# A change to a kernel

A Trainium2 kernel in Tile for eight cores. Each change is traced through the code before it is run; then its result is given, and at the end why.

## The inputs

From the reference program:

~~~python
kernel_name = 'mk_macaron_d1_jaxref_r4_24a286'
~~~

The reference program's inputs, by name, type and shape, before any split over the cores:

~~~text
L0_attn_x: bfloat16 [2, 2048, 256]
L0_attn_Wq: bfloat16 [256, 256]
L0_attn_bq: bfloat16 [256]
L0_attn_Wk: bfloat16 [256, 256]
L0_attn_bk: bfloat16 [256]
L0_attn_Wv: bfloat16 [256, 256]
L0_attn_bv: bfloat16 [256]
L0_attn_Wo: bfloat16 [256, 256]
L0_attn_bo: bfloat16 [256]
L0_ffn_gate_w: bfloat16 [16, 256]
L0_ffn_Wg: bfloat16 [16, 512, 256]
L0_ffn_Wu: bfloat16 [16, 512, 256]
L0_ffn_Wd: bfloat16 [16, 256, 512]
L0_ffn_Ws_g: bfloat16 [512, 256]
L0_ffn_Ws_u: bfloat16 [512, 256]
L0_ffn_Ws_d: bfloat16 [256, 512]
~~~

## The kernel

This version passes the check below. Parts that the changes do not touch are left out, as marked.

~~~python
import numpy as np
import ml_dtypes
import concourse.bass as bass
from concourse import mybir
from concourse.libnrt import (
    PhysicalAddress,
    get_dma_mask_from_physical,
    logical_to_physical_core_id,
)
from concourse.kernels.custom_comms.operand import DstId, remote_transfer
BF = mybir.dt.bfloat16
F32 = mybir.dt.float32
I32 = mybir.dt.int32
U32 = mybir.dt.uint32
U16 = mybir.dt.uint16
I16 = mybir.dt.int16
F16 = mybir.dt.float16
A = mybir.AluOpType
ACTF = mybir.ActivationFunctionType
AX = mybir.AxisListType
PSUM = bass.MemoryType.PSUM
P = 128
NT = 16
D = 256
FF = 512
T = 16
STEPS = (2048, 128, 8, 1, 16)
EPS = 1e-5
G4 = ("core_b", "hbm")
SAFE = 64.0
def input_shard_spec():
    return {
        "L0_attn_x": ("core_a", None, None),
        "L0_attn_Wq": (G4, None),
        "L0_attn_Wk": (G4, None),
        "L0_attn_Wv": (G4, None),
        "L0_attn_bq": (G4,),
        "L0_attn_bk": (G4,),
        "L0_ffn_Wg": (G4, None, None),
        "L0_ffn_Wu": (G4, None, None),
        "L0_ffn_Wd": (G4, None, None),
    }
def _consts():
# ... lines 44 to 50 left out
    f["iota16"] = np.tile(np.arange(16, dtype=np.float32), (P, 1))
# ... lines 52 to 56 left out
    f["onesb"] = ob
    f["ident"] = np.eye(P, dtype=np.float32)
    sel = np.zeros((P, P), np.float32)
    for m in range(P):
# ... lines 61 to 97 left out
    tok = np.tile(np.arange(16)[None, :] * P + p[:, None], (1, 4))
    row, exp = np.arange(P) // 4, np.arange(P) % 4
    same = (exp[:, None] == exp[None, 0:64]).astype(np.float32)
    above = same * (row[:, None] == row[None, 0:64] + 1)
# ... lines 102 to 104 left out
def _pack(d, np_dt):
    off, cols, c = {}, [], 0
    for k, v in d.items():
        off[k] = (c, v.shape[1])
        cols.append(v)
        c += v.shape[1]
    return off, np.concatenate(cols, 1).astype(np_dt), c
NODE = 128
NOSYNC = mybir.DependencyInfo(mybir.DependencyClass.NoSync, mybir.DependencyReason.SCHED_ONLY)
SYNC = mybir.DependencyInfo(mybir.DependencyClass.Sync, mybir.DependencyReason.DATA)
def _phys(lg, node_id):
    return logical_to_physical_core_id(lg, node_id, trn_type="TRN2")
def exchange(tc, sends, outs, expect, after=(), to=None):
    nc = tc.nc
    with tc.collective(
        replica_groups=[list(range(8))], shared_outs=outs, sems=len(outs), alternate_barrier_sems=True
    ) as cc:
        same = [_phys(l, 0) for l in range(NODE)] == [_phys(l, 1) for l in range(NODE)]
        for arm in tc.SwitchCoreId([mybir.EngineType.Pool], n=NODE if same else 4 * NODE):
            nid = arm.node_id_4 & 1
            ps = arm.pa.phys
            lg = next(l for l in range(NODE) if _phys(l, nid) == ps)
            me = lg % 8
            for i, piece in enumerate(sends(me)):
                taken = 0
                trs = []
                for dst_rank, dst, src, n in piece:
                    pd = _phys(lg - me + dst_rank, nid)
                    free = get_dma_mask_from_physical(ps, pd) & ~taken
                    mine = [e for e in range(16) if free >> e & 1][:n]
                    assert len(mine) == n, (ps, pd, bin(free))
                    m = sum(1 << e for e in mine)
                    taken |= m
                    pa = PhysicalAddress.from_phys(pd)
                    trs.append(
                        remote_transfer(
                            dst_ids=[DstId(rid=pa.rid, pnc=pa.pnc)],
                            dma_engine_mask=m,
                            remote_sem=cc.sems[i].sem,
                            src=src,
                            dst=dst,
                        )
                    )
                if trs:
                    sent = cc.remote_dma_fused(trs)
                    for d in after:
                        tc.add_manual_dep(sent.ins, d.name, SYNC, reason="sends what these accumulate")
                else:
                    cc.wait_entry_barrier(synchronizes=[])
            if to is not None and me == to:
                for i, o in enumerate(outs):
                    cc.wait_inc(cc.sems[i], expect, acquire=[o])
        if to is None:
            for i, o in enumerate(outs):
                cc.wait_inc(cc.sems[i], expect, acquire=[o])
def kernel(tc, ins, outs):
    nc = tc.nc
    V, S, G, PE, SP = nc.vector, nc.scalar, nc.gpsimd, nc.tensor, nc.sync
# ... lines 163 to 179 left out
    with es:
        cst = es.enter_context(tc.tile_pool(name="cst", bufs=1))
        pers = es.enter_context(tc.tile_pool(name="pers", bufs=1))
        x_sb = pers.tile([P, NT, D], BF, name="x_sb", tag="rec")
        xv = x.rearrange("(j p) d -> p j d", p=P)
        idb = cst.tile([P, P], BF, name="idb")
        SP.dma_start(out=idb[:], in_=idram[:])
        g_sb = cst.tile([16, D], BF, name="g_sb")
        S.dma_start(out=g_sb[:], in_=ins["L0_ffn_gate_w"][:])
        SP.dma_start(out=x_sb[:, 0:4], in_=xv[:, 0:4])
        S.dma_start(out=x_sb[:, 4:8], in_=xv[:, 4:8])
        SP.dma_start(out=x_sb[:, 8:12], in_=xv[:, 8:12])
        xload = S.dma_start(out=x_sb[:, 12:16], in_=xv[:, 12:16]).ins
        cb = cst.tile([P, bn], BF, name="cb")
        cf = cst.tile([P, fn], F32, name="cf")
        x_own = pers.tile([P, 4, D], BF, name="x_own")
        SP.dma_start(
            out=x_own[:],
            in_=x[bass.ds(own * 512, 512), :].rearrange("(a p) d -> p a d", p=P),
        )
        ch = cst.tile([P, hn], F16, name="ch")
        def F(k):
            o, n = foff[k]
            return cf[:, o : o + n]
        def B(k):
            o, n = boff[k]
            return cb[:, o : o + n]
        def H(k):
            o, n = hoff[k]
            return ch[:, o : o + n]
        ident = idb[:]
        iox = cst.tile([P, 2, 16, 32], I16, name="iox")
        thr16 = cst.tile([P, len(STEPS), T, 4], I16, name="thr16")
        mhalf = cst.tile([P, 4], F32, name="mhalf")
        G.memset(mhalf[:], -0.5)
        ones = cst.tile([P, P], BF, name="ones")
        V.memset(ones[:], 1.0)
        zero512 = cst.tile([P, 512], BF, name="zero512")
        V.memset(zero512[:], 0.0)
        rank_read = cst.tile([P, 1], BF, name="rank_read")
        V.tensor_copy(out=rank_read[:], in_=ones[:, bass.ds(own_v, 1)])
        wT = es.enter_context(tc.tile_pool(name="wT", bufs=1))
        sm = es.enter_context(tc.tile_pool(name="sm", bufs=2))
        work = es.enter_context(tc.tile_pool(name="work", bufs=2))
        wes = contextlib.ExitStack()
        wst = wes.enter_context(tc.tile_pool(name="wst", bufs=2))
        for o_, i_ in ((cf, fdram), (ch, hdram), (cb, bdram)):
            SP.dma_start(out=o_[:], in_=i_[:])
        def load(eng, out, in_):
            d = eng.dma_start(out=out, in_=in_)
            tc.add_manual_dep(d.ins, xload.name, SYNC, reason="the token rows come first")
        wgT = wT.tile([P, 4, 2, FF], BF, name="wgT")
        wuT = wT.tile([P, 4, 2, FF], BF, name="wuT")
        wdT = wT.tile([P, 4, 4, D], BF, name="wdT")
        wsgT = wT.tile([P, 2, FF], BF, name="wsgT")
        wsuT = wT.tile([P, 2, FF], BF, name="wsuT")
        wsdT = wT.tile([P, 4, D], BF, name="wsdT")
        def load_t(out, in_):
            d = SP.dma_start_transpose(out=out, in_=in_)
            tc.add_manual_dep(d.ins, xload.name, SYNC, reason="the token rows come first")
# ... lines 240 to 246 left out
        tab = [nc.dram_tensor(f"tab{i}", [2048, 264], U16) for i in range(2)]
        accd = [nc.dram_tensor(f"accd{i}", [2048, D], BF) for i in range(2)]
        zero = cst.tile([P, D], BF, name="zero")
        G.memset(zero[:], 0.0)
        wqkT = wT.tile([P, 2, 2, P], BF, name="wqkT")
        wvT = wT.tile([P, 2, 64], BF, name="wvT")
        woT = wT.tile([P, 4, D + 32], BF, name="woT")
        bqk_pad = wT.tile([P, 2], F32, name="bqk_pad")
        btot = wT.tile([1, D], BF, name="btot")
        gT = wT.tile([P, 2, 16], BF, name="gT")
        gTf = wT.tile([P, 2, 16], F32, name="gTf")
        gs = wT.tile([P, 16], F32, name="gs")
        def chain(after, inst):
            if after is not None:
                tc.add_manual_dep(inst.ins, after.name, NOSYNC, reason="the engine takes the work in this order")
            return inst.ins
        def ln_stats(src, n):
            st = sm.tile([P, n, 6], F32, name=f"st{n}")
            mv = sm.tile([P, n, 2], F32, name=f"mv{n}")
            sd = sm.tile([P, n], F32, name=f"sd{n}")
            r = sm.tile([P, n], F32, name=f"rstd{n}")
            q = 4 if n == NT else 2
            for j in range(n):
                V.bn_stats(out=st[:, j], in_=src[:, j])
                stats_done = V.bn_aggr(out=mv[:, j], in_=st[:, j]).ins
                if j % q == q - 1:
                    c = slice(j + 1 - q, j + 1)
                    i_ = G.tensor_scalar(out=sd[:, c], in0=mv[:, c, 1], scalar1=EPS, scalar2=None, op0=A.add)
                    if j >= q:
                        tc.add_manual_dep(i_.ins, powed.name, NOSYNC, reason="one after the other")
                    powed = G.tensor_tensor(out=r[:, c], in0=sd[:, c], in1=mhalf[:, 0:q], op=A.pow).ins
            return mv, r, stats_done, powed
        def neg_mean(mv, r, n, after):
            nm = sm.tile([P, n], F32, name=f"nm{n}")
            chain(after, V.scalar_tensor_tensor(out=nm[:], in0=mv[:, :, 0], scalar=-1.0, in1=r[:], op0=A.mult, op1=A.mult))
            return nm
        def warm(ps, n, after, **kw):
            t = ps.tile([P, 3, 512] if kw["tag"] == "S" else [P, 1, 512], F32, name="warm", **kw)[:, 0]
            for _ in range(n):
                after = chain(after, PE.matmul(t, ones[:], zero512[:], start=True, stop=True, skip_group_check=True))
            return after
        def transpose_w2(ps, src, dst, eng, after=None):
            t = ps.tile([P, 2, FF], BF, tag="tr", bufs=2, name="trt")
            for kd in range(2):
                for f in range(4):
                    after = chain(after, PE.transpose(t[:, kd, f * P : f * P + P], src[:, f, kd * P : kd * P + P], ident))
            eng(dst, t[:])
            return after
        def transpose_wd(ps, src, dst, eng, after=None):
            t = ps.tile([P, 4, D], BF, tag="tr", bufs=2, name="trt")
            for f in range(4):
                for kd in range(2):
                    after = chain(after, PE.transpose(t[:, f, kd * P : kd * P + P], src[:, kd, f * P : f * P + P], ident))
            eng(dst, t[:])
            return after
        def softmax16(lg, raw, mean, g_sum, rs, n):
            bc = lambda t: t.unsqueeze(2).to_broadcast([P, n, 16])
            V.tensor_tensor(out=lg, in0=bc(mean), in1=g_sum.unsqueeze(1).to_broadcast([P, n, 16]), op=A.mult)
            V.tensor_tensor(out=lg, in0=raw, in1=lg, op=A.subtract)
            mx = sm.tile([P, n], F32, name=f"mx{n}")
# ... lines 307 to 310 left out
            sm_ = sm.tile([P, n], F32, name=f"sum{n}")
# ... lines 312 to 314 left out
        def topk(ps, sc, between):
            TH = lambda step: thr16[:, STEPS.index(step)]
            small = lambda name, dt=I16: sm.tile([P, NT, 4], dt, name=name)
            nbc = lambda n: n.unsqueeze(1).to_broadcast([P, NT, 4])
            key = small("key")
            V.tensor_scalar(out=key[:], in0=sc, scalar1=32768.0, scalar2=32767.0, op0=A.mult, op1=A.min)
            mm = None
            def count(k, hi, hstep, lo, lstep, TL, mm):
                ch = work.tile([P, NT, T, 4], BF, name="ch")
                cl = work.tile([P, NT, TL, 4], BF, name=f"cl{TL}")
                at_ = ps.tile([64, TL, 4], F32, tag="e", bufs=2, name="at_")
                v = None
                for j0, j1 in ((0, 10), (10, NT)):
                    v = chain(v, V.tensor_tensor(
                        out=ch[:, j0:j1], in0=hi[:, j0:j1].unsqueeze(2).to_broadcast([P, j1 - j0, T, 4]),
                        in1=TH(hstep).unsqueeze(1).to_broadcast([P, j1 - j0, T, 4]), op=A.is_ge,
# ... lines 331 to 333 left out
                for j0, j1 in ((0, 10), (10, NT)):
                    v = chain(v, V.tensor_tensor(
                        out=cl[:, j0:j1], in0=lo[:, j0:j1].unsqueeze(2).to_broadcast([P, j1 - j0, TL, 4]),
                        in1=TH(lstep)[:, 0:TL].unsqueeze(1).to_broadcast([P, j1 - j0, TL, 4]), op=A.is_ge,
                    ))
                    for j in range(j0, j1):
                        mm = chain(mm, PE.matmul(
                            at_[:].rearrange("p t e -> p (t e)"), ch[:, j].rearrange("p t e -> p (t e)"),
                            cl[:, j].rearrange("p t e -> p (t e)"), start=(j == 0), stop=(j == NT - 1),
                        ))
                ats = sm.tile([64, TL, 4], F16, name=f"ats{TL}")
# ... lines 345 to 347 left out
                cnt = ps.tile([64, TL, 4], F32, tag="e", bufs=2, name="cnt")
                mm = chain(mm, PE.matmul(cnt[:], H("here")[0:64], ats[:], start=True, stop=False))
                mm = chain(mm, PE.matmul(
                    cnt[:], H("above")[0:64], ats[:, 0:1].to_broadcast([64, TL, 4]), start=False, stop=True
                ))
                ind = sm.tile([64, TL, 4], F16, name=f"ind{TL}")
                tot = sm.tile([64, 1], F16, name="tot")
# ... lines 355 to 358 left out
                n = ps.tile([P, 4], F32, tag="e", bufs=2, name="n")
                mm = chain(mm, PE.matmul(n[:], tot[:].to_broadcast([64, P]), H("exp")[0:64], start=True, stop=True))
                return n[:], between(k, mm, v)
            nib = small("nib")
            V.tensor_scalar(out=nib[:], in0=key[:], scalar1=15 * 128, scalar2=None, op0=A.bitwise_and)
# ... lines 364 to 370 left out
            def low(step, src, dst):
                def f(v):
                    return dst, chain(v, V.tensor_scalar(out=dst[:], in0=src[:], scalar1=step, scalar2=None, op0=A.bitwise_and))
                return f
            fine1 = small("fine1", F32)
# ... lines 376 to 382 left out
            M = sm.tile([P, 4, 2, NT], BF, name="M")
# ... lines 384 to 388 left out
            run = sm.tile([P, P], BF, name="run")
            V.tensor_tensor_scan(out=run[:], data0=F("half"), data1=mf, initial=0.0, op0=A.mult, op1=A.add)
            cs = ps.tile([P, P], F32, tag="e", bufs=2, name="cs")
            PE.matmul(cs[:], B("trim1"), mf, start=True, stop=False)
            mm = PE.matmul(cs[:], ones[:], run[:], start=False, stop=True).ins
            rank = sm.tile([P, 4, 2, NT], F32, name="rank")
            V.tensor_tensor(out=rank[:].rearrange("p e c j -> p (e c j)"), in0=cs[:], in1=mf, op=A.mult)
            pos = sm.tile([P, 4, NT], I16, name="pos")
            V.scalar_tensor_tensor(out=pos[:], in0=rank[:, :, 0], scalar=-1.0, in1=rank[:, :, 1], op0=A.add, op1=A.add)
            return pos, mm
        def route(ps, pos, e0):
            pf = pos[:, e0 : e0 + 2].rearrange("p e j -> p (e j)")
            dig = sm.tile([P, 2, 32], I16, name="dig")
            for i, m in enumerate((-16, 15)):
                V.tensor_scalar(out=dig[:, i], in0=pf, scalar1=m, scalar2=None, op0=A.bitwise_and)
            hot = work.tile([P, 2, 16, 32], F16, name="hot", bufs=2)
# ... lines 405 to 408 left out
            Bl = work.tile([P, 16, 32], F16, name="Bl", bufs=2)
# ... lines 410 to 412 left out
            t16 = ps.tile([16, 2, 16], F32, tag="e", bufs=2, name="t16")
# ... lines 414 to 417 left out
            t16s = sm.tile([16, 32], F16, name="t16s")
            V.tensor_copy(out=t16s[:], in_=t16[:].rearrange("p a b -> p (a b)"))
            sp = ps.tile([P, 2, 32], F32, tag="e", bufs=2, name="sp")
            for k in range(2):
                spread = PE.matmul(sp[:, k], H("spread")[0:16, k * P : k * P + P], t16s[:], start=True, stop=True)
            pr = sm.tile([P, 4, 16], F32, name="pr")
# ... lines 424 to 427 left out
            idx = sm.tile([P, 2, 2], I32, name="idx", bufs=4)
            with nc.allow_low_precision("a sum with one nonzero term"):
                last = V.tensor_reduce(out=idx[:].rearrange("p k e -> p (k e)"), in_=pr[:], axis=AX.X, op=A.add)
            return idx, last.ins, spread.ins
        def ffn(ps, stage, sc, xs, xo, base, done, between=None, idle=None, nwarm=0):
            def glu_half(xT, wg, wu, n, h, f0, after):
                step = 512 // n
                gp = ps.tile([P, step, n], F32, tag="g", bufs=2, name="gp")
                up = ps.tile([P, step, n], F32, tag="u", bufs=2, name="up")
                for w, o in ((wg, gp), (wu, up)):
                    for f in range(step):
                        for kd in range(2):
                            after = chain(after, PE.matmul(
                                o[:, f], w[:, kd, (f0 + f) * P : (f0 + f + 1) * P], xT[:, kd], start=(kd == 0), stop=(kd == 1),
                            ))
                ga = work.tile([P, step, n], BF, name="ga", bufs=3)
# ... lines 444 to 446 left out
            hs = work.tile([P, 4, 512], BF, name="hs", bufs=1)
            half = []
            def shared_piece(i, after):
                f0 = i // 2
                if i % 2 == 0:
                    half[:] = [
                        ps.tile([P, 512], F32, tag="g", bufs=2, name="gp"), ps.tile([P, 512], F32, tag="u", bufs=2, name="up")
                    ]
                for kd in range(2):
                    after = chain(after, PE.matmul(
                        half[i % 2][:], (wsgT, wsuT)[i % 2][:, kd, f0 * P : f0 * P + P], xs[:, kd], start=(kd == 0), stop=(kd == 1),
                    ))
                if i % 2:
                    ga = work.tile([P, 2, 256], BF, name="ga", bufs=3)
# ... lines 461 to 465 left out
            def shared_mult(after):
                while late:
                    f0, gv, up = late.pop()
                    chain(after, V.scalar_tensor_tensor(out=hs[:, f0], in0=gv, scalar=0.5, in1=up[:], op0=A.mult, op1=A.mult))
            if between is None:
                def between(k, after, compared):
                    shared_mult(compared)
                    for i in (2 * k, 2 * k + 1):
                        after = shared_piece(i, after)
                    return warm(ps, 1, after, tag="tr", bufs=2)
            pos, sorted_ = topk(ps, sc, between)
            mm = sorted_
            shared_mult(mm)
            xg = []
            idxs = []
            for e0 in (0, 2):
                idx, routed, PE_last = route(ps, pos, e0)
                idxs += [idx[:, :, 0:1], idx[:, :, 1:2]]
                for e in range(2):
                    for k in range(2):
                        t = work.tile([P, 264], U16, name="xg", bufs=8)
# ... lines 487 to 496 left out
            else:
                mm = warm(ps, 14, PE_last, tag="g", bufs=2)
            def rows(e, mm, dv):
                tp = ps.tile([P, 2, 256], BF, tag="tr", bufs=2, name="tp")
                for kd in range(2):
                    for k in range(2):
                        mm = chain(
                            mm, PE.transpose(tp[:, kd, k * P : k * P + P], xg[2 * e + k][:, kd * P : kd * P + P].bitcast(BF), ident)
                        )
                xgT = work.tile([P, 2, 256], BF, name="xgT")
                return mm, chain(dv, V.tensor_copy(out=xgT[:], in_=tp[:])), xgT
            scat = []
            def down(e, h, mm):
                o = [ps.tile([P, D], F32, tag="e", bufs=2, name="eop") for _ in range(2)]
                for k in range(2):
                    for f in range(4):
                        mm = chain(mm, PE.matmul(o[k][:], h[:, f, k * P : k * P + P], wdT[:, e, f], start=(f == 0), stop=(f == 3)))
                for k in range(2):
                    w = xg[2 * e + k][:, 256:264].bitcast(F32)[:, e : e + 1]
                    eo = work.tile([P, D], BF, name="eo", bufs=4)
# ... lines 517 to 523 left out
                    for o_ in scat[2 * e - 2 : 2 * e] if e else []:
                        tc.add_manual_dep(sd, o_.name, SYNC, reason="accumulates after the previous expert")
# ... lines 526 to 528 left out
            for e in range(4):
                h = work.tile([P, 4, 256], BF, name="he", bufs=2)
# ... lines 531 to 540 left out
                elif e < 3:
                    tc.add_manual_dep(dv2, dv.name, NOSYNC, reason="the next rows are ready sooner")
# ... lines 543 to 545 left out
            acc = pers.tile([P, 4, D], F32, name="acc")
            for a2 in range(2):
                o = ps.tile([P, 2, D], F32, tag="e", bufs=2, name="so")
                for a in range(2):
                    for f in range(4):
                        last = PE.matmul(
                            o[:, a], hs[:, f, (2 * a2 + a) * P : (2 * a2 + a + 1) * P], wsdT[:, f],
                            start=(f == 0), stop=(f == 3),
                        ).ins
                V.tensor_tensor(out=acc[:, 2 * a2 : 2 * a2 + 2], in0=o[:], in1=base[:, 2 * a2 : 2 * a2 + 2], op=A.add)
            last = idle(last) or last
            if nwarm:
                warm(ps, nwarm, last, tag="g", bufs=2)
            rec = pers.tile([P, 2, 4, 2, D], BF, name="rec", tag="rec")
            def sends(me):
                b0 = me - me % 4
                return [
                    [
                        (
                            b0 + w, rec[:, a2, me % 4],
                            accd[stage][512 * w + 256 * a2 : 512 * w + 256 * a2 + 256, :].rearrange("(a p) d -> p a d", p=P), 4,
                        )
                        for w in range(4)
                    ]
                    for a2 in range(2)
                ]
            exchange(tc, sends, [rec[:, 0], rec[:, 1]], 16, scat[-2:])
            for a2 in range(2):
                o = ps.tile([P, 2, D], F32, tag="e", bufs=2, name="rs")
                for s in range(4):
                    PE.matmul(
                        o[:].rearrange("p a d -> p (a d)"), ident,
                        rec[:, a2, s].rearrange("p a d -> p (a d)"),
                        start=(s == 0), stop=(s == 3),
                    )
                done(a2, o[:], acc[:, 2 * a2 : 2 * a2 + 2])
        with tc.tile_pool(name="ps1", bufs=1, space=PSUM) as ps, tc.tile_pool(name="f1", bufs=1) as f1:
            warm(ps, 7, None, tag="g", bufs=2)
            g0 = ps.tile([P, 2, 16], BF, tag="tr", bufs=2, name="g0")
            for kd in range(2):
                PE.transpose(g0[:, kd], g_sb[:, kd * P : kd * P + P], ident[0:16, 0:16])
            S.copy(out=gT[:], in_=g0[:])
            S.copy(out=gTf[:], in_=g0[:])
            g1 = ps.tile([P, 16], F32, tag="e", bufs=2, name="g1")
            for kd in range(2):
                PE.matmul(g1[:], ones[:], gT[:, kd], start=(kd == 0), stop=(kd == 1))
            S.copy(out=gs[:], in_=g1[:])
            raw = ps.tile([P, NT, 16], F32, tag="e", bufs=2, name="raw")
            for q in range(4):
                t = ps.tile([P, 2, 512], BF, tag="tr", bufs=2, name="xt")
                for kd in range(2):
                    for j in range(4):
                        PE.transpose(t[:, kd, j * P : j * P + P], x_sb[:, 4 * q + j, kd * P : kd * P + P], ident)
                xT = work.tile([P, 2, 512], BF, name="xT")
                S.copy(out=xT[:], in_=t[:])
                for j in range(4):
                    for kd in range(2):
                        lastraw = PE.matmul(raw[:, 4 * q + j], xT[:, kd, j * P : j * P + P], gT[:, kd], start=(kd == 0), stop=(kd == 1)).ins
                warm(ps, 1, lastraw, tag="g", bufs=2)
            warm(ps, 24, lastraw, tag="g", bufs=2)
            mv, rs, _, pow16 = ln_stats(x_sb, NT)
            i_ = chain(pow16, G.tensor_copy(out=thr16[:].rearrange("p k t e -> p (k t e)"), in_=F("thr")))
            lg = f1.tile([P, NT, 16], F32, name="lg")
            sc1 = f1.tile([P, NT, 4], F32, name="sc1")
            ssum, scaled = softmax16(lg[:], raw[:], mv[:, :, 0], gs[:], rs[:], NT)
            V.tensor_tensor(
                out=sc1[:], in0=lg[:, :, bass.ds(own_v * 4, 4)], in1=ssum[:].unsqueeze(2).to_broadcast([P, NT, 4]), op=A.mult
            )
            nm = neg_mean(mv, rs, NT, scaled)
            tabs = work.tile([P, NT, 264], U16, name="tabs", tag="st", bufs=1)
            G.tensor_copy(out=tabs[:, :, 256:264].bitcast(F32), in_=sc1[:])
            for j in range(NT):
                o_ = tabs[:, j, 0:256].bitcast(BF)
# ... lines 619 to 626 left out
            wq_sb = wst.tile([64, 3, D], BF, name="wq_sb", bufs=1)
            for i, n in enumerate(("Wq", "Wk", "Wv")):
                SP.dma_start(out=wq_sb[:, i], in_=ins["L0_attn_" + n][:])
            bqk = wst.tile([64, 2], BF, name="bqk", bufs=1)
            SP.dma_start(out=bqk[:, 0:1], in_=ins["L0_attn_bq"][:].unsqueeze(1))
            SP.dma_start(out=bqk[:, 1:2], in_=ins["L0_attn_bk"][:].unsqueeze(1))
            bv_sb = wst.tile([P, 2], BF, name="bv_sb", bufs=1)
            SP.dma_start(out=bv_sb[:], in_=ins["L0_attn_bv"][:].rearrange("(k p) -> p k", p=P))
            bo_sb = wst.tile([1, D], BF, name="bo_sb", bufs=1)
            SP.dma_start(out=bo_sb[:], in_=ins["L0_attn_bo"][:].unsqueeze(0))
            wo_nat = wst.tile([P, 2, D], BF, name="wo_nat", bufs=1)
            SP.dma_start(out=wo_nat[:], in_=ins["L0_attn_Wo"][:].rearrange("(k p) i -> p k i", p=P))
            xno = f1.tile([P, 4, D], U16, name="xno")
            G.tensor_copy(out=xno[:], in_=tabs[:, bass.ds(own_g * 4, 4), 0:256])
            for i, k in enumerate(("iota256", "iota16")):
                chain(tabbed, G.tensor_copy(out=iox[:, i], in_=F(k).unsqueeze(2).to_broadcast([P, 16, 32])))
            xnoT = f1.tile([P, 2, 512], BF, name="xnoT")
            def between(k, after, compared):
                return warm(ps, 5, after, tag="tr", bufs=2)
            def xno_late(after):
                t = ps.tile([P, 2, 512], BF, tag="tr", bufs=2, name="xt")
                for kd in range(2):
                    for a in range(4):
                        after = chain(after, PE.transpose(t[:, kd, a * P : a * P + P], xno[:, a, kd * P : kd * P + P].bitcast(BF), ident))
                S.copy(out=xnoT[:], in_=t[:])
                return xnoT[:], warm(ps, 4, after, tag="tr", bufs=2)
            btb = pers.tile([P, D], F32, name="btb")
            def attention_weights(last):
                for i in range(2):
                    t = ps.tile([P, 2, P], F32, tag="e", bufs=2, name="wqp")
                    for kd in range(2):
                        PE.matmul(t[:, kd], wq_sb[:, i, kd * P : kd * P + P], B("permq")[0:64], start=True, stop=True)
                    S.copy(out=wqkT[:, i], in_=t[:])
                t = ps.tile([P, 2, 64], F32, tag="e", bufs=2, name="wvp")
                for kd in range(2):
                    PE.matmul(t[:, kd], wq_sb[:, 2, kd * P : kd * P + P], ident[0:64, 0:64], start=True, stop=True)
                S.copy(out=wvT[:], in_=t[:])
                t = ps.tile([P, 2], F32, tag="e", bufs=2, name="bqp")
                PE.matmul(t[:], B("permq")[0:64], bqk[:], start=True, stop=True)
                V.tensor_copy(out=bqk_pad[:], in_=t[:])
                wop = wst.tile([P, 2, 16, 32], BF, name="wop", bufs=1)
                V.memset(wop[:], 0.0)
                V.tensor_copy(out=wop[:, :, :, 0:16], in_=wo_nat[:].rearrange("p k (h i) -> p k h i", i=16))
                for s in range(4):
                    t = ps.tile([P, D], BF, tag="tr", bufs=2, name="wot")
                    for k in range(2):
                        PE.transpose(t[:, k * P : k * P + P], wop[:, k, 4 * s : 4 * s + 4].rearrange("p h i -> p (h i)"), ident)
                    S.copy(out=woT[:, s, 0:D], in_=t[:])
                t = ps.tile([P, 4, 16], F32, tag="e", bufs=2, name="wogp")
                for s in range(4):
                    for k in range(2):
                        PE.matmul(
                            t[:, s], wop[:, k, 4 * s : 4 * s + 4].rearrange("p h i -> p (h i)"), gT[:, k], start=(k == 0), stop=(k == 1)
                        )
                V.tensor_copy(out=woT[:, :, D : D + 16], in_=t[:])
                V.tensor_tensor(out=woT[:, :, D + 16 : D + 32], in0=t[:], in1=woT[:, :, D : D + 16], op=A.subtract)
                wnT = wst.tile([P, 2, D], BF, name="wnT", bufs=1)
                t = ps.tile([P, 2, D], BF, tag="tr", bufs=2, name="wnt")
                for ki in range(2):
                    for ko in range(2):
                        PE.transpose(t[:, ki, ko * P : ko * P + P], wo_nat[:, ko, ki * P : ki * P + P], ident)
                S.copy(out=wnT[:], in_=t[:])
                t = ps.tile([1, D], F32, tag="e", bufs=2, name="btp")
                for ki in range(2):
                    PE.matmul(t[:], bv_sb[:, ki : ki + 1], wnT[:, ki], start=(ki == 0), stop=(ki == 1))
                V.tensor_tensor(out=btot[:], in0=t[:], in1=bo_sb[:], op=A.add)
                t = ps.tile([P, D], F32, tag="e", bufs=2, name="btb")
                last = PE.matmul(t[:], ones[0:1, :], btot[:], start=True, stop=True).ins
                S.copy(out=btb[:], in_=t[:])
                return last
            x1e = pers.tile([P, 4, D + 32], F32, name="x1e")
            x1 = x1e[:, :, 0:D]
            G.memset(x1e[:, :, D + 16 : D + 32], 0.0)
            def done1(a2, o, acc):
                V.tensor_tensor(out=x1[:, 2 * a2 : 2 * a2 + 2], in0=o, in1=acc, op=A.add)
            ffn(ps, 0, sc1[:], None, xno_late, x_own, done1, between, attention_weights, 10)
            mv1, rs1, stats1, powed1 = ln_stats(x1, 4)
            xn1 = f1.tile([P, 4, D], BF, name="xn1")
            for a in range(4):
                i_ = V.tensor_scalar(
                    out=xn1[:, a], in0=x1[:, a], scalar1=mv1[:, a, 0:1], scalar2=rs1[:, a : a + 1], op0=A.subtract, op1=A.mult
                )
                chain(stats1, i_)
            xn1T = pers.tile([P, 2, 512], BF, name="xn1T")
            for a2 in range(2):
                t = ps.tile([P, 2, 256], BF, tag="tr", bufs=2, name="xt")
                for a in range(2):
                    for kd in range(2):
                        last = PE.transpose(t[:, kd, a * P : a * P + P], xn1[:, 2 * a2 + a, kd * P : kd * P + P], ident).ins
                copied = S.copy(out=xn1T[:, :, 256 * a2 : 256 * a2 + 256], in_=t[:]).ins
            table = cst.tile([P, 1], F32, name="table")
            chain(copied, S.activation(out=table[:], in_=ones[:, 0:1], func=ACTF.Exp))
            for a in range(4):
                chain(powed1, G.tensor_tensor(out=x1[:, a], in0=x1[:, a], in1=btb[:], op=A.add))
            last = warm(ps, 10, last, tag="g", bufs=2)
            x1T = f1.tile([P, 2, 512], F32, name="x1T")
            for kd in range(2):
                t = ps.tile([P, 512], F32, tag="tr", bufs=2, name="x1t")
                for a in range(4):
                    last = chain(last, PE.transpose(t[:, a * P : a * P + P], x1[:, a, kd * P : kd * P + P], F("ident")))
                S.copy(out=x1T[:, kd], in_=t[:])
            last = warm(ps, 3, last, tag="g", bufs=2)
            t = ps.tile([P, 4, 16], F32, tag="e", bufs=2, name="x1g")
            for a in range(4):
                for kd in range(2):
                    last = chain(last, PE.matmul(t[:, a], x1T[:, kd, a * P : a * P + P], gTf[:, kd], start=(kd == 0), stop=(kd == 1)))
            S.copy(out=x1e[:, :, D : D + 16], in_=t[:])
            warm(ps, 4, last, tag="g", bufs=2)
        wes.close()
        xall = pers.tile([P, 4, 2, 512], BF, name="xall", tag="part")
        exchange(
            tc,
            lambda me: [[
                (me - me % 4 + w, xall[:, me % 4].rearrange("p k t -> p (k t)"), xn1T[:].rearrange("p k t -> p (k t)"), 4)
                for w in range(4)
            ]],
            [xall[:]],
            16,
        )
        recy = pers.tile([P, 4, 512], BF, name="recy")
        with tc.tile_pool(name="at", bufs=1) as at:
            ropet = work.tile([P, 2048], F32, name="ropet", tag="st", bufs=1)
            for h in range(4):
                SP.dma_start(out=ropet[32 * h : 32 * h + 32], in_=rdram[:])
            Qt = at.tile([P, 2048], BF, name="Qt")
            Kt = at.tile([P, 2048], BF, name="Kt")
            Vt = at.tile([P, NT, 4, 32], BF, name="Vt")
            V.memset(Vt[:], 1.0)
            yT = at.tile([P, 4, 512], BF, name="yT")
            def qkv_v(ps, o):
                tv = ps.tile([P, 4, 64], F32, tag="O", bufs=2, name="tv")
                for a in range(4):
                    for kd in range(2):
                        PE.matmul(tv[:, a], xall[:, o, kd, a * P : a * P + P], wvT[:, kd], start=(kd == 0), stop=(kd == 1))
                return V.tensor_copy(out=Vt[:, 4 * o : 4 * o + 4, :, 0:16], in_=tv[:].rearrange("p a (h i) -> p a h i", i=16))
            rotated = {}
            def proj(o, i, t):
                for kd in range(2):
                    PE.matmul(t, wqkT[:, i, kd], xall[:, o, kd], start=(kd == 0), stop=(kd == 1))
                tr = at.tile([P, 512], BF, name="qkr", bufs=3)
                rotated[o, i] = tr
                return V.scalar_tensor_tensor(
                    out=tr[:], in0=t, scalar=bqk_pad[:, i : i + 1], in1=ropet[:, o * 512 : o * 512 + 512], op0=A.add, op1=A.mult,
                )
            def rope(o, i, t, act=False):
                tb = slice(o * 512, o * 512 + 512)
                PE.matmul(t, B("msum"), rotated[o, i][:], start=True, stop=True)
                if i == 1:
                    return V.tensor_scalar(out=Kt[:, tb], in0=t, scalar1=F("onesb"), scalar2=None, op0=A.add)
                if act:
                    return S.copy(out=Qt[:, tb], in_=t)
                return V.tensor_copy(out=Qt[:, tb], in_=t)
            def steps(ps, o):
                spare = lambda: ps.tile([P, 512], F32, tag="O", bufs=2, name="pj1")[:]
                return [
                    lambda: proj(o, 0, spare()), lambda: rope(o, 0, spare()),
                    lambda: proj(o, 1, spare()), lambda: rope(o, 1, spare()), lambda: qkv_v(ps, o),
                ]
            def groups_of(q0, w):
                d = q0 // P
                if w == 512:
                    bk = [[(kt, h, 0, 0, 512)] for kt in range(d + 1) for h in range(4)]
                    bk += [[(d + 1, h, 0, 128, 384), (d + 3, h, 384, 384, 128)] for h in range(4)]
                    bk += [[(d + 2, h, 0, 256, 256)] for h in range(4)]
                else:
                    bk = [[(kt, h, 0, 0, 256), (kt + 1, h, 256, 0, 256)] for kt in range(0, d, 2) for h in range(4)]
                    bk += [[(d, h, 0, 0, 256), (d + 1, h, 256, 128, 128)] for h in range(4)]
                n = len(bk) - 4
                return [bk[i : min(i + 3, n)] for i in range(0, n, 3)] + [bk[n : n + 2], bk[n + 2 :]]
            CHUNKS = ((0, 512), (512, 512), (1024, 512), (1536, 256), (1792, 256))
            def attention(ps, before):
                def emit_s(q0, g):
                    t = ps.tile([P, 3, 512], F32, tag="S", bufs=2, name="St")
                    for n, bank in enumerate(g):
                        for kt, h, off, c0, w in bank:
                            PE.matmul(
                                t[:, n, off : off + w], Kt[32 * h : 32 * h + 32, kt * P : kt * P + P],
# ... lines 804 to 808 left out
                    p = at.tile([P, 3, 512], BF, name="Pt", bufs=6)
# ... lines 810 to 823 left out
                def norm(q0, w, O):
                    if w == 512:
                        oc = at.tile([P, w], F32, name="oc", bufs=1)
                        V.tensor_copy(out=oc[:], in_=O[:])
                        O = oc
                    dn = at.tile([P, w], F32, name=f"dn{w}", bufs=1)
                    V.stream_shuffle(dn[:], O[:, 0:w], [16 + i % 16 for i in range(32)])
                    rd = at.tile([P, w], F32, name=f"rd{w}", bufs=1)
                    for c in range(0, w, 256):
                        V.reciprocal(out=rd[:, c : c + 256], in_=dn[:, c : c + 256])
                    c = q0 % 512
                    V.tensor_tensor(out=yT[:, q0 // 512, c : c + w], in0=O[:, 0:w], in1=rd[:], op=A.mult)
# ... lines 836 to 849 left out
                def dummy(o, n):
                    for _ in range(n):
                        PE.matmul(o, ones[:], zero512[:, 0 : o.shape[-1]], start=False, stop=False, skip_group_check=True)
# ... lines 853 to 855 left out
                def flush(keep):
                    last = None
                    while len(pend) >= 4 + keep:
                        last = emit_pv(pend[0][0], pend[0][1], [(b_, p_) for _, _, b_, p_, _ in pend[:4]], pend[0][4])
                        del pend[:4]
                    return last if not pend else None
                for c, (q0, w) in enumerate(CHUNKS):
                    O = ps.tile([P, 512], F32, tag="O", bufs=2, name="O")
                    for n, g in enumerate(groups_of(q0, w)):
                        for f in before.get((c, n), ()):
                            done = f()
                            if done is not None:
                                chain(masks[-2], done)
                        pend += [(q0, w, b_, p_, O) for b_, p_ in emit_s(q0, g)]
                        flush(3 if c == 4 and n >= 8 else 7)
                        if live and not before.get((c, n)):
                            dummy(live[0][0][:, 0 : live[0][1]], 2 * (512 // live[0][1]))
                last = flush(0)
                return lambda n: warm(ps, n, last, tag="S", bufs=2)
            flag = at.tile([1, 1], I32, name="flag")
            sqs = at.tile([P, 4, 2, 512], BF, name="sqs")
            guard_t = {}
            def squares(c):
                for i, t in enumerate((Qt, Kt)):
                    v = t[:, c * 512 : c * 512 + 512]
                    G.tensor_tensor(out=sqs[:, c, i], in0=v, in1=v, op=A.mult)
            def norms(ps):
                n2 = ps.tile([P, 512], F32, tag="O", bufs=2, name="n2")
                for c in range(4):
                    for i, w in enumerate(("lq", "lk")):
                        PE.matmul(n2[32 * c : 32 * c + 32], B(w), sqs[:, c, i], start=(i == 0), stop=(i == 1), skip_group_check=True)
                guard_t["m"] = at.tile([P, 1], F32, name="n2m")
                V.tensor_reduce(out=guard_t["m"][:], in_=n2[:], axis=AX.X, op=A.max)
            def guard(ps):
                nt = ps.tile([1, P], F32, tag="O", bufs=2, name="n2t")
                PE.transpose(nt[:], guard_t["m"][:], F("ident"))
                n8 = at.tile([1, 32], F32, name="n8")
                V.tensor_reduce(out=n8[:], in_=nt[:].rearrange("p (c k) -> p k c", c=4), axis=AX.X, op=A.max)
                n4 = at.tile([1, 4], F32, name="n4")
                V.tensor_tensor(out=n4[:], in0=n8[:, 0:4], in1=n8[:, 4:8], op=A.mult)
                n1 = at.tile([1, 1], F32, name="n1")
                V.tensor_reduce(out=n1[:], in_=n4[:], axis=AX.X, op=A.max)
                V.tensor_scalar(out=flag[:], in0=n1[:], scalar1=(4.0 * SAFE) ** 2, scalar2=None, op0=A.is_gt)
            def true_max():
                with tc.tile_pool(name="psm", bufs=1, space=PSUM) as ps:
                    red = at.tile([P, 64, 4], F32, name="red")
                    V.memset(red[:], -1e30)
                    for h in range(4):
                        for qt in range(NT):
                            for c in range(qt // 4 + 1):
                                n = min(4, qt + 1 - 4 * c) * P
                                t = ps.tile([P, 512], F32, tag="m", bufs=4, name="mt")
# ... lines 908 to 916 left out
                    mneg = at.tile([P, 64], F32, name="mneg")
                    V.tensor_reduce(out=mneg[:], in_=red[:], axis=AX.X, op=A.max)
                    V.tensor_scalar(out=mneg[:], in0=mneg[:], scalar1=-1.0, scalar2=None, op0=A.mult)
                    for i in range(3):
                        hb = at.tile([P, 64], BF, name="hb", bufs=1)
                        V.tensor_copy(out=hb[:], in_=mneg[:])
                        V.tensor_tensor(out=mneg[:], in0=mneg[:], in1=hb[:], op=A.subtract)
                        t = ps.tile([64, P], BF, tag="m", bufs=4, name="mtt")
                        PE.transpose(t[:], hb[:], ident)
                        hs_ = at.tile([64, P], BF, name="hs_", bufs=1)
                        V.tensor_copy(out=hs_[:], in_=t[:])
# ... lines 928 to 931 left out
            with tc.tile_pool(name="ps3", bufs=1, space=PSUM) as ps:
                t3 = [ps.tile([P, 3, 512], F32, tag="S", bufs=2, name="pj") for _ in range(2)]
                for i in (1, 0):
                    proj(0, i, t3[i][:, 0])
                busy = lambda i, n: [
                    PE.matmul(t3[i][:, 2], ones[:], zero512[:], start=True, stop=True, skip_group_check=True) for _ in range(n)
                ]
# ... lines 939 to 941 left out
                rope(0, 0, t3[0][:, 1], True)
                busy(0, 2)
                chain(keyed, qkv_v(ps, 0))
                s1, s2, s3 = steps(ps, 1), steps(ps, 2), steps(ps, 3)
                keep_warm = attention(
                    ps,
                    {
                        (0, 0): [lambda: chain(keyed, s1[0]()) and None],
                        (0, 2): [s1[1]],
                        (0, 3): [s1[2]],
                        (1, 0): [s1[3], lambda: squares(0), lambda: squares(1)],
                        (1, 1): [s1[4]],
                        (1, 3): [s2[0]],
                        (1, 4): [s2[1]],
                        (1, 6): [s2[2]],
                        (1, 7): [s2[3]],
                        (1, 9): [s2[4]],
                        (2, 0): [lambda: squares(2)],
                        (2, 2): [s3[0]],
                        (2, 4): [s3[1]],
                        (2, 6): [s3[2]],
                        (2, 8): [s3[3]],
                        (2, 10): [s3[4]],
                        (2, 12): [lambda: squares(3)],
                        (3, 5): [lambda: norms(ps)],
                        (3, 7): [lambda: guard(ps)],
                    },
                )
                keep_warm(14)
            bad = nc.values_load(flag[0:1, 0:1], min_val=0, max_val=1)
            with tc.If(bad):
                true_max()
                with tc.tile_pool(name="ps5", bufs=1, space=PSUM) as ps:
                    attention(ps, {})
            exchange(
                tc,
                lambda me: [[(me - me % 4 + w, recy[:, me % 4], yT[:, w], 4) for w in range(4)]],
                [recy[:]],
                16,
            )
        with tc.tile_pool(name="ps4", bufs=1, space=PSUM) as ps, tc.tile_pool(name="f2", bufs=1) as f2:
            x2e = pers.tile([P, 4, D + 32], F32, name="x2e")
            x2 = x2e[:, :, 0:D]
            warm(ps, 5, None, tag="tr", bufs=2)
            for a in range(4):
                o = ps.tile([P, D + 32], F32, tag="e" if a % 2 == 0 else "u", bufs=2, name="wo")
                for s in range(4):
                    last = PE.matmul(o[:], recy[:, s, a * P : a * P + P], woT[:, s], start=(s == 0), stop=(s == 3))
                V.tensor_tensor(out=x2e[:, a], in0=o[:], in1=x1e[:, a], op=A.add)
            warm(ps, 22, last.ins, tag="g", bufs=2)
            lp = f2.tile([P, 4, 16], F32, name="lp")
            V.tensor_tensor(out=lp[:], in0=x2e[:, :, D : D + 16], in1=x2e[:, :, D + 16 : D + 32], op=A.add)
            mv2, rs2, stats2, _ = ln_stats(x2, 4)
            lg2 = f2.tile([P, 4, 16], F32, name="lg2")
            ssum, scaled = softmax16(lg2[:], lp[:], mv2[:, :, 0], gs[:], rs2[:], 4)
            scs = pers.tile([P, 4, 4, 4], F32, name="scs")
# ... lines 998 to 1001 left out
            scr = pers.tile([P, 4, 4, 4], F32, name="scr")
            xr = pers.tile([P, 4, 4, D], BF, name="xr", tag="rec")
            nm2 = neg_mean(mv2, rs2, 4, scaled)
            xn2b = pers.tile([P, 4, D], BF, name="xn2b")
            for a in range(4):
# ... lines 1007 to 1014 left out
                tc.add_manual_dep(i_.ins, scored.name, NOSYNC, reason="the scores are sent first")
            exchange(
                tc,
                lambda me: [[
                    (me - me % 4 + w, scr[:, me % 4].rearrange("p a e -> p (a e)"), scs[:, w].rearrange("p a e -> p (a e)"), 4)
                    for w in range(4)
# ... lines 1021 to 1024 left out
            exchange(
                tc,
                lambda me: [[
                    (me - me % 4 + w, xr[:, me % 4].rearrange("p a d -> p (a d)"), xn2b[:].rearrange("p a d -> p (a d)"), 4)
                    for w in range(4)
# ... lines 1030 to 1033 left out
            t = ps.tile([P, 2, 512], BF, tag="tr", bufs=2, name="xt")
            for kd in range(2):
                for a in range(4):
                    PE.transpose(t[:, kd, a * P : a * P + P], xn2b[:, a, kd * P : kd * P + P], ident)
            xn2Tb = f2.tile([P, 2, 512], BF, name="xn2Tb")
            S.copy(out=xn2Tb[:], in_=t[:])
            t2v = tab[1][:].rearrange("(j p) c -> p j c", p=P)
            SP.dma_start(out=t2v[:, :, 0:256], in_=xr[:].rearrange("p o a d -> p (o a) d").bitcast(U16))
            sc2 = scr[:].rearrange("p o a e -> p (o a) e")
            S.dma_start(out=t2v[:, :, 256:264], in_=sc2.bitcast(U16))
            yall = work.tile([P, 8, 4, D], BF, name="yall", tag="st", bufs=1)
            yb = pers.tile([P, 4, D], BF, name="yb")
            ov = out.rearrange("(r a p) d -> p r a d", r=8, p=P)
            def done2(a2, o, acc):
                a = slice(2 * a2, 2 * a2 + 2)
                V.tensor_tensor(out=yb[:, a], in0=o, in1=acc, op=A.add)
                exchange(
                    tc,
                    lambda me: [[(0, yall[:, me, a].rearrange("p a d -> p (a d)"), yb[:, a].rearrange("p a d -> p (a d)"), 8)] if me else []],
                    [yall[:, :, a]], 7 * 8, to=0,
                )
            ffn(ps, 1, sc2, xn2Tb[:], None, x2, done2, None, lambda last: None if chain(last, V.memset(yall[:], 0.0)) else None, 22)
            for a2 in range(2):
                a = slice(2 * a2, 2 * a2 + 2)
# ... lines 1058 to 1061 left out
~~~

## The check

Each version is built for the chip and then run in the instruction-level simulator with its race detector on. The run must end, and the outputs must be finite and agree with the reference within bounds. A version can fail by a data race, a semaphore race, a deadlock, NaN or inf, wrong values, a read of memory that it has not written, or a refusal by the build. The simulator fills memory that was never written with NaN and refuses most reads of bytes that still belong to an earlier tile. Tile gives a tile its slot at its first write; tiles of one tag take their slots in the order in which the code first writes them, while other ready work may be reordered; a deadlock over slots is found when the kernel is built. The race detector takes semaphore waits and drains, with what follows from them, as order. Queue order serves between TensorE's matmuls and transposes, except in the row-tile case below; on another engine it does not order a compute instruction's write after an earlier compute instruction's read, whatever the distance. It also counts as data races, when nothing orders them, two engines on one PSUM bank and 32-partition quadrant, reads included; two matmuls from different row tiles of one tiling mode into one bank and quadrant; and two Pool instructions in which different Q7 cores both read or both write the same 16 partitions, the cores being counted from each operand's start partition. A wait on an engine's compute instruction covers its earlier compute instructions. Most reads of SBUF or PSUM bytes last written under another tensor's name are refused, padding included.

## Change 1, to the kernel above

~~~diff
--- before.py
+++ after.py
@@ -699,7 +699,7 @@
             G.memset(x1e[:, :, D + 16 : D + 32], 0.0)
             def done1(a2, o, acc):
                 V.tensor_tensor(out=x1[:, 2 * a2 : 2 * a2 + 2], in0=o, in1=acc, op=A.add)
-            ffn(ps, 0, sc1[:], None, xno_late, x_own, done1, between, attention_weights, 10)
+            ffn(ps, 0, sc1[:], None, xno_late, x_own, done1, between, attention_weights, 16)
             mv1, rs1, stats1, powed1 = ln_stats(x1, 4)
             xn1 = f1.tile([P, 4, D], BF, name="xn1")
             for a in range(4):
@@ -718,20 +718,7 @@
             chain(copied, S.activation(out=table[:], in_=ones[:, 0:1], func=ACTF.Exp))
             for a in range(4):
                 chain(powed1, G.tensor_tensor(out=x1[:, a], in0=x1[:, a], in1=btb[:], op=A.add))
-            last = warm(ps, 10, last, tag="g", bufs=2)
-            x1T = f1.tile([P, 2, 512], F32, name="x1T")
-            for kd in range(2):
-                t = ps.tile([P, 512], F32, tag="tr", bufs=2, name="x1t")
-                for a in range(4):
-                    last = chain(last, PE.transpose(t[:, a * P : a * P + P], x1[:, a, kd * P : kd * P + P], F("ident")))
-                S.copy(out=x1T[:, kd], in_=t[:])
-            last = warm(ps, 3, last, tag="g", bufs=2)
-            t = ps.tile([P, 4, 16], F32, tag="e", bufs=2, name="x1g")
-            for a in range(4):
-                for kd in range(2):
-                    last = chain(last, PE.matmul(t[:, a], x1T[:, kd, a * P : a * P + P], gTf[:, kd], start=(kd == 0), stop=(kd == 1)))
-            S.copy(out=x1e[:, :, D : D + 16], in_=t[:])
-            warm(ps, 4, last, tag="g", bufs=2)
+            warm(ps, 16, last, tag="g", bufs=2)
         wes.close()
         xall = pers.tile([P, 4, 2, 512], BF, name="xall", tag="part")
         exchange(
@@ -776,6 +763,18 @@
                 if act:
                     return S.copy(out=Qt[:, tb], in_=t)
                 return V.tensor_copy(out=Qt[:, tb], in_=t)
+            x1T = {}
+            def x1_turn(ps, kd):
+                t = ps.tile([P, 512], F32, tag="O", bufs=2, name="x1t")
+                for a in range(4):
+                    PE.transpose(t[:, a * P : a * P + P], x1[:, a, kd * P : kd * P + P], F("ident"))
+                x1T[kd] = at.tile([P, 512], F32, name="x1T", tag=("dn512", "rd512")[kd], bufs=1)
+                V.tensor_copy(out=x1T[kd][:], in_=t[:])
+            def x1_score(ps, a):
+                t = ps.tile([P, 512], F32, tag="O", bufs=2, name="x1g")
+                for kd in range(2):
+                    PE.matmul(t[:, 0:16], x1T[kd][:, a * P : a * P + P], gTf[:, kd], start=(kd == 0), stop=(kd == 1))
+                V.tensor_copy(out=x1e[:, a, D : D + 16], in_=t[:, 0:16])
             def steps(ps, o):
                 spare = lambda: ps.tile([P, 512], F32, tag="O", bufs=2, name="pj1")[:]
                 return [
@@ -963,7 +962,13 @@
                         (2, 8): [s3[3]],
                         (2, 10): [s3[4]],
                         (2, 12): [lambda: squares(3)],
+                        (3, 4): [lambda: x1_turn(ps, 0)],
+                        (3, 6): [lambda: x1_turn(ps, 1)],
                         (3, 5): [lambda: norms(ps)],
+                        (4, 4): [lambda: x1_score(ps, 0)],
+                        (4, 5): [lambda: x1_score(ps, 1)],
+                        (4, 6): [lambda: x1_score(ps, 2)],
+                        (4, 7): [lambda: x1_score(ps, 3)],
                         (3, 7): [lambda: guard(ps)],
                     },
                 )
~~~

### Trace

1. Hunks in order.
   - `ffn(..., attention_weights, 16)`: `nwarm` goes from 10 to 16, giving more matmuls into one PSUM tile of tag "g".
   - Phase-1 tail: removes the `f1` tile `x1T` (4 KiB per partition), eight transposes into two "tr" tiles, the "x1g" tile of tag "e", the ScalarE copy into `x1e[:, :, D:D+16]` and three warm runs. One `warm(ps, 16, last, tag="g", bufs=2)` replaces them.
   - New `x1_turn` and `x1_score`: PSUM tiles of tag "O", and SBUF tiles in `at` under tags "dn512" and "rd512".
   - The `before` dictionary gains (3,4), (3,6), (4,4), (4,5), (4,6) and (4,7).

2. Warm counts. `warm` writes one [P,1,512] fp32 tile, 2048 bytes or one bank, with `start=True, stop=True` each time. Nobody reads it. In the tail, `last` is the final `PE.transpose(...).ins` of the `xn1T` loop, a valid instruction for `chain`. Sixteen trips repeat what ten did, on one engine and one bank. This closes.

3. Are the moved reads still supplied? `x1e` is in `pers`, `gTf` in `wT` and `F("ident")` in `cst`. `wes.close()` closes only `wst`. `gTf` is written by `S.copy(out=gTf[:], in_=g0[:])`. The last write of `x1` is `G.tensor_tensor(out=x1[:, a], in0=x1[:, a], in1=btb[:], op=A.add)`, and both the removed and the new transposes follow it in code, so the operand value is the same. Tile derives the GpSimd-to-TensorE wait from the access.

4. Who writes the score columns before they are read? `x2e[:, a] = o + x1e[:, a]` reads all D+32 columns. Columns 0..255 come from `done1` and the bias add, and D+16..D+31 from `G.memset`. Columns D..D+15 now come from `x1_score(ps, a)` for a = 0, 1, 2, 3, all four being in the dictionary. Does every key occur? For q0=1536, w=256, d=12: 24 + 4 = 28 banks, n=24, eight groups of three plus two, so n runs 0..9 and holds 4 and 6. For q0=1792, d=14: 28 + 4 = 32 banks, n=28, ten groups plus two, so 0..11 holds 4..7. All six callbacks run, the turns before the scores.

5. Indices and legality. Turn kd=0, a=0 puts features 0..127 of tokens 0..127 in columns 0..127; a=3 fills columns 384..511. The copy moves all 512 columns. Score a=2 takes columns 256..383 as stationary operand with `gTf[:, kd]`, giving [128,16], summed over kd with start on 0 and stop on 1, as the removed matmuls did. All operands are fp32 and the output is fp32. VectorE reads PSUM and writes SBUF, both allowed. Only columns 0..15 of the score tile are written and read. The first matmul's start clears bits only in that tile's own bank, which no other live tile shares. This closes.

6. Can the borrowed tags collide with `norm`? Its tiles are `name=f"dn{w}"` and `name=f"rd{w}"` with bufs=1, so the 512-wide ones serve chunks 0 to 2. Chunks 0, 1 and 2 have 12, 28 and 44 banks, all multiples of four. `flush(7)` pops four while at least 11 are pending, so 8 remain at the end of chunk 2. In chunk 3: group 0 makes 11, leaving 7; group 1 makes 10; group 2 makes 13, leaving 9, and this pops the last batch of chunk 2. Group 3 makes 12, leaving 8, and starts chunk 3. Thus the last 512-wide PV precedes (3,4). The call of `norm` is in left-out lines of `emit_pv`; the queue shows only the batch that ends the chunk.

7. If `norm` follows that batch, "dn512" passes from the shuffle result to `x1T[0]` after the reciprocal, and "rd512" to `x1T[1]` after the final multiply. Tile holds the first write until the release. Chunks 3 and 4 use "dn256" and "rd256", so nothing else asks for the two slots before (4,7). Each tile is 2048 bytes, the size already in its slot, and the copy writes all of it, so no bytes under the old name are read.

8. What about `attention(ps, {})` under `If(bad)`? It asks for "dn512" again, after the last `x1_score` in code, so the `x1T` tiles have all their accessors earlier. With an empty dictionary it does not recompute scores, and need not, since `x1` does not depend on attention.

9. The "O" slots: two banks beside "S" at 2 × 3 banks, eight in all, unchanged. At (3,4), O of chunk 3 holds one slot from group 3. The other was O of chunk 2, copied out by `V.tensor_copy(out=oc[:], in_=O[:])`, or an earlier spare. `x1_turn(0)`, `norms`, `x1_turn(1)` and `guard` then pass through the free slot in code order at groups 4, 5, 6, 7. Each ends in a VectorE read that depends on nothing later.

10. Chunk 4 is tighter, because a 256-wide `norm` reads O directly. Eight are pending at the end of chunk 3 (112 pushed, 104 popped). Group 0: 11, leaving 7; group 1: 10; group 2: 13, leaving 9, which ends O of chunk 3; group 3: 12, leaving 8, which first writes O of chunk 4. At (4,4) the score tile waits for the norm of chunk 3, whose matmuls are already issued. Scores 1 to 3 each wait for the preceding VectorE copy. O of chunk 4 keeps its slot throughout. No cycle appears in these waits.

11. Could a `dummy` keep an old O alive past the new tile? It writes `live[0][0]`, and its upkeep is in left-out lines. A spare is likewise requested after a finished O in chunk 2: O of chunk 1 ends at (2,2), with callbacks at (2,4) and dummies at (2,5). The new keys themselves suppress `dummy` in their groups. The unseen upkeep remains a residue.

12. PSUM conflicts: full-height transposes and matmuls share no bank with the live O or S tiles. Reuse of a bank after PV is ordered through VectorE's read. The Trainium skill says TensorE matmuls complete in program order, while engines need a semaphore between them; Tile emits one for the copy before the next slot owner. The new callbacks return None, so `chain(masks[-2], done)` is skipped.

13. Weighing: the riskiest new access is `x1T[kd]` in the "dn512"/"rd512" slots, closed by the count that ends chunk 2 in group 2 of chunk 3, ahead of (3,4). Next is the score tile in "O", closed by the end of chunk 3's PV at (4,2). No fault emerges; the unseen `emit_pv` and `live` lines leave some doubt. The forecast is a pass.

Verdict before the run: it passes the check (chance of passing: 85 in 100).

### Result

The version passed the check.

## Why change 1 passed

A near version deadlocked:

~~~text
concourse.bass_interp.DeadlockException: Deadlock detected!
Tile dn512_3206 (needed by I-3207, InstStreamShuffle from kernel.py::829) is waiting for a slot of tag 'dn512' (without tag= or offset=, a tile's tag is its name) of pool 'at' (bufs=1); all of that tag's slots are held by x1T_3180.
Tile x1g_3393 (needed by I-3394, InstMatmult from kernel.py::776) is waiting for a slot of tag 'O' of pool 'ps3' (bufs=2); all of that tag's slots are held by x1g_3380, x1t_3212.
[cut]
~~~

From that version to this one:

~~~diff
--- before.py
+++ after.py
@@ -963,11 +963,11 @@
                         (2, 10): [s3[4]],
                         (2, 12): [lambda: squares(3)],
-                        (3, 1): [lambda: x1_turn(ps, 0)],
-                        (3, 3): [lambda: x1_turn(ps, 1)],
+                        (3, 4): [lambda: x1_turn(ps, 0)],
+                        (3, 6): [lambda: x1_turn(ps, 1)],
                         (3, 5): [lambda: norms(ps)],
-                        (4, 1): [lambda: x1_score(ps, 0)],
-                        (4, 2): [lambda: x1_score(ps, 1)],
-                        (4, 4): [lambda: x1_score(ps, 2)],
-                        (4, 5): [lambda: x1_score(ps, 3)],
+                        (4, 4): [lambda: x1_score(ps, 0)],
+                        (4, 5): [lambda: x1_score(ps, 1)],
+                        (4, 6): [lambda: x1_score(ps, 2)],
+                        (4, 7): [lambda: x1_score(ps, 3)],
                         (3, 7): [lambda: guard(ps)],
                     },
~~~

The place most easily broken is the borrowed "dn512"/"rd512" slots, each with bufs=1. Chunk 2's `norm` also writes both, and its last PV batch is popped only in group 2 of chunk 3, since 8 banks are still pending when that chunk begins and `flush(7)` pops at 11 or more. `(3, 4): [lambda: x1_turn(ps, 0)]` runs after that batch, so `norm` first-writes both slots and `x1T` merely waits for its release.

The near version had `(3, 1): [lambda: x1_turn(ps, 0)]`, before that batch. Tile's stated rule, slots taken in code order of first writes, gave "dn512" to x1T_3180; the message shows dn512_3206, for the shuffle, waiting on it. x1T_3180 is released only after the four scores. Those also need `x1T[1]`, which (likely) waits for "rd512" behind the same `norm`, because the turn at (3, 3) follows it. So x1t_3212 is never copied out and x1g_3380 cannot finish; they hold both "O" slots and x1g_3393 waits.

Now the scores at (4, 4) to (4, 7) come after the PV batch that ends chunk 3's O in group 2 of chunk 4. O of chunk 4 keeps one slot and the scores share the other in turn.

On a chip. No chip run of this version is shown, and a pass in the simulator leaves that open.

The trace in hindsight. The forecast was right. Step 6 decided it, with step 7: recounting gives 8 pending at the end of chunk 2, then 11 to 7, 10, 13 to 9, so its last batch falls in group 2, ahead of (3, 4). Step 10's count for chunk 4 also recounts, 112 pushed and 104 popped. Steps 6, 7 and 11 rested on left-out lines for the call of `norm` and the upkeep of `live`. The pass settles for the checker that `norm` of chunk 2 comes early enough and that `dummy` causes no failure here; the near version's message agrees that it falls between the turns at (3, 1) and (3, 3).

To carry over. When new tiles borrow a bufs=1 tag from work that a pending queue delays, count the queue to find the last delayed first write of that tag. Place the borrower's first write after it if the borrower's release depends on that same work.
